# First-layer setup: splitting the scaling and three-part decomposition of the two head pairs between the Vector engine and GpSimd

A Trainium2 kernel in raw Bass, reviewed for correctness before it was run.

## The reference

~~~python
import numpy as np
import jax
import jax.numpy as jnp
def _softmax(x, axis=-1):
    return jax.nn.softmax(x, axis=axis)
def _gelu(x):
    return jax.nn.gelu(x, approximate=True)
def _silu(x):
    return jax.nn.silu(x)
def _sigmoid(x):
    return jax.nn.sigmoid(x)
def _layernorm(x, axis=-1, eps=1e-05):
    m = jnp.mean(x, axis=axis, keepdims=True)
    v = jnp.var(x, axis=axis, keepdims=True)
    return (x - m) / jnp.sqrt(v + eps)
def _scatter_add(tgt, idx, src, axis=0):
    return tgt.at[idx].add(src)
def _segment_sum(src, seg, n):
    return jax.ops.segment_sum(src, seg, n)
kernel_name = 'mk_gnn_resnorm_d4_gnn_r32_f0f7fb'
def setup_inputs(seed: int=0):
    np.random.seed(seed)
    _w = jnp.asarray
    def _rec_inputs():
        import jax
        import jax.numpy as jnp
        _gk = jax.random.key(seed)
        x = -0.0005121 + 1.001 * jax.random.normal(jax.random.fold_in(_gk, 1), (3125, 64), jnp.float32)
        _s = jax.random.randint(jax.random.fold_in(_gk, 2), (50000,), 0, 3125, jnp.int32)
        _d = jax.random.randint(jax.random.fold_in(_gk, 3), (50000,), 0, 3125, jnp.int32)
        _loop = jnp.arange(3125, dtype=jnp.int32)
        src = jnp.concatenate([_s, _d, _loop])
        dst = jnp.concatenate([_d, _s, _loop])
        _o = jnp.argsort(dst, stable=True)
        src = src[_o]
        dst = dst[_o]
        edge_attr_3 = 0.000438201 + 0.99985 * jax.random.normal(jax.random.fold_in(_gk, 12), (103125, 3), jnp.float32)
        edge_attr_32 = 0.000189758 + 1.00013 * jax.random.normal(jax.random.fold_in(_gk, 13), (103125, 32), jnp.float32)
        edge_attr_64 = -6.74381e-05 + 0.999835 * jax.random.normal(jax.random.fold_in(_gk, 14), (103125, 64), jnp.float32)
        edge_weight = jax.random.uniform(jax.random.fold_in(_gk, 16), (103125,), jnp.float32, 0.0, 0.999999)
        return (x, src, dst, edge_attr_3, edge_attr_32, edge_attr_64, edge_weight)
    x, src, dst, edge_attr_3, edge_attr_32, edge_attr_64, edge_weight = _rec_inputs()
    def _L0_gnn_setup():
        import jax, jax.numpy as jnp
        import numpy as np
        N_NODES = 50000
        N_EDGES = 15625
        FEAT = 64
        HEADS = 4
        key = jax.random.key(seed)
        ks = jax.random.split(key, 8)
        x = jax.random.normal(ks[0], (N_NODES, FEAT), jnp.float32)
        edge_index = jax.random.randint(ks[1], (2, N_EDGES), 0, N_NODES)
        edge_vec = jax.random.normal(ks[2], (N_EDGES, 3), jnp.float32)
        edge_len = jax.random.uniform(ks[3], (N_EDGES,), jnp.float32)
        w_proj = jax.random.normal(ks[4], (HEADS, FEAT, FEAT), jnp.float32) / np.float32(np.sqrt(FEAT))
        xav = np.float32(np.sqrt(6.0 / (HEADS + FEAT)))
        radial_score = jax.random.uniform(ks[5], (HEADS, FEAT), jnp.float32, -xav, xav)
        tangential_score = jax.random.uniform(ks[6], (HEADS, FEAT), jnp.float32, -xav, xav)
        radial_distance_scale = jnp.array(1.0, jnp.float32)
        w_out = jax.random.normal(ks[7], (FEAT, FEAT), jnp.float32) / np.float32(np.sqrt(FEAT))
        return {'x': x, 'edge_index': edge_index, 'edge_vec': edge_vec, 'edge_len': edge_len, 'w_proj': w_proj, 'radial_score': radial_score, 'tangential_score': tangential_score, 'radial_distance_scale': radial_distance_scale, 'w_out': w_out}
    _L0_gnn_all = _L0_gnn_setup()
    _L0_gnn_in = {k: v for k, v in _L0_gnn_all.items() if k in ('w_proj', 'radial_score', 'tangential_score', 'radial_distance_scale', 'w_out')}
    del _L0_gnn_all
    def _L1_gnn_setup():
        import jax, jax.numpy as jnp
        import numpy as np
        N, E, D = (3125, 50000, 64)
        L = 3
        EPS = 1e-05
        def _layer_norm(h, g, b):
            mu = jnp.mean(h, axis=-1, keepdims=True)
            var = jnp.var(h, axis=-1, keepdims=True)
            return (h - mu) * jax.lax.rsqrt(var + EPS) * g + b
        key = jax.random.key(seed)
        ks = jax.random.split(key, 8)
        s = 0.05
        return {'x': jax.random.normal(ks[0], (N, D), jnp.float32), 'edge_src': jax.random.randint(ks[1], (E,), 0, N, jnp.int32), 'edge_dst': jax.random.randint(ks[2], (E,), 0, N, jnp.int32), 'w_l': (jax.random.normal(ks[3], (L, D, D)) * s).astype(jnp.float32), 'b_l': jnp.zeros((L, D), jnp.float32), 'w_r': (jax.random.normal(ks[4], (L, D, D)) * s).astype(jnp.float32), 'gamma': jnp.ones((L, D), jnp.float32), 'beta': jnp.zeros((L, D), jnp.float32), 'w_res': (jax.random.normal(ks[5], (D, D)) * s).astype(jnp.float32), 'b_res': jnp.zeros((D,), jnp.float32), 'w_fc': (jax.random.normal(ks[6], (D, D)) * s).astype(jnp.float32), 'b_fc': jnp.zeros((D,), jnp.float32)}
    _L1_gnn_all = _L1_gnn_setup()
    _L1_gnn_in = {k: v for k, v in _L1_gnn_all.items() if k in ('w_l', 'b_l', 'w_r', 'gamma', 'beta', 'w_res', 'b_res', 'w_fc', 'b_fc')}
    del _L1_gnn_all
    def _L2_gnn_setup():
        import jax, jax.numpy as jnp
        import numpy as np
        import math
        N_NODES = 50000
        N_EDGES = 50000
        DIM = 64
        HEADS = 8
        EDGE_DIM = 32
        def graph_softmax(src, index, num_segments):
            smax = jax.ops.segment_max(src, index, num_segments=num_segments)
            smax = jnp.where(jnp.isfinite(smax), smax, 0.0)
            e = jnp.exp(src - smax[index])
            ssum = jax.ops.segment_sum(e, index, num_segments=num_segments) + 1e-12
            return e / ssum[index]
        key = jax.random.key(seed)
        ks = jax.random.split(key, 12)
        s = 1.0 / math.sqrt(DIM)
        se = 1.0 / math.sqrt(EDGE_DIM)
        return {'x': jax.random.normal(ks[0], (N_NODES, DIM), jnp.float32), 'edge_index': jax.random.randint(ks[1], (2, N_EDGES), 0, N_NODES), 'edge_attr': jax.random.normal(ks[2], (N_EDGES, EDGE_DIM), jnp.float32), 'WQ': jax.random.normal(ks[3], (DIM, DIM), jnp.float32) * s, 'bQ': jnp.zeros((DIM,), jnp.float32), 'WK': jax.random.normal(ks[4], (DIM, DIM), jnp.float32) * s, 'bK': jnp.zeros((DIM,), jnp.float32), 'WV': jax.random.normal(ks[5], (DIM, DIM), jnp.float32) * s, 'bV': jnp.zeros((DIM,), jnp.float32), 'WO': jax.random.normal(ks[6], (DIM, DIM), jnp.float32) * s, 'bO': jnp.zeros((DIM,), jnp.float32), 'We1': jax.random.normal(ks[7], (EDGE_DIM, EDGE_DIM), jnp.float32) * se, 'be1': jnp.zeros((EDGE_DIM,), jnp.float32), 'We2': jax.random.normal(ks[8], (EDGE_DIM, HEADS), jnp.float32) * se, 'be2': jnp.zeros((HEADS,), jnp.float32)}
    _L2_gnn_all = _L2_gnn_setup()
    _L2_gnn_in = {k: v for k, v in _L2_gnn_all.items() if k in ('WQ', 'bQ', 'WK', 'bK', 'WV', 'bV', 'WO', 'bO', 'We1', 'be1', 'We2', 'be2')}
    del _L2_gnn_all
    def _L3_gnn_setup():
        import jax, jax.numpy as jnp
        import numpy as np
        N_NODES = 50000
        N_EDGES = 1250000
        D_FEAT = 64
        key = jax.random.key(seed)
        k1, k2, k3 = jax.random.split(key, 3)
        x = jax.random.normal(k1, (N_NODES, D_FEAT), dtype=jnp.float32)
        edge_attr = jax.random.normal(k2, (N_EDGES, D_FEAT), dtype=jnp.float32)
        edge_index = jax.random.randint(k3, (2, N_EDGES), 0, N_NODES, dtype=jnp.int64)
        return {'x': x, 'edge_attr': edge_attr, 'edge_index': edge_index}
    _L3_gnn_all = _L3_gnn_setup()
    _L3_gnn_in = {k: v for k, v in _L3_gnn_all.items() if k in ()}
    del _L3_gnn_all
    return {'x': x, 'src': src, 'dst': dst, 'edge_attr_3': edge_attr_3, 'edge_attr_32': edge_attr_32, 'edge_attr_64': edge_attr_64, 'edge_weight': edge_weight, 'L0_gnn_w_proj': _L0_gnn_in['w_proj'], 'L0_gnn_radial_score': _L0_gnn_in['radial_score'], 'L0_gnn_tangential_score': _L0_gnn_in['tangential_score'], 'L0_gnn_radial_distance_scale': _L0_gnn_in['radial_distance_scale'], 'L0_gnn_w_out': _L0_gnn_in['w_out'], 'L1_gnn_w_l': _L1_gnn_in['w_l'], 'L1_gnn_b_l': _L1_gnn_in['b_l'], 'L1_gnn_w_r': _L1_gnn_in['w_r'], 'L1_gnn_gamma': _L1_gnn_in['gamma'], 'L1_gnn_beta': _L1_gnn_in['beta'], 'L1_gnn_w_res': _L1_gnn_in['w_res'], 'L1_gnn_b_res': _L1_gnn_in['b_res'], 'L1_gnn_w_fc': _L1_gnn_in['w_fc'], 'L1_gnn_b_fc': _L1_gnn_in['b_fc'], 'L2_gnn_WQ': _L2_gnn_in['WQ'], 'L2_gnn_bQ': _L2_gnn_in['bQ'], 'L2_gnn_WK': _L2_gnn_in['WK'], 'L2_gnn_bK': _L2_gnn_in['bK'], 'L2_gnn_WV': _L2_gnn_in['WV'], 'L2_gnn_bV': _L2_gnn_in['bV'], 'L2_gnn_WO': _L2_gnn_in['WO'], 'L2_gnn_bO': _L2_gnn_in['bO'], 'L2_gnn_We1': _L2_gnn_in['We1'], 'L2_gnn_be1': _L2_gnn_in['be1'], 'L2_gnn_We2': _L2_gnn_in['We2'], 'L2_gnn_be2': _L2_gnn_in['be2']}
def reference(x, src, dst, edge_attr_3, edge_attr_32, edge_attr_64, edge_weight, L0_gnn_w_proj, L0_gnn_radial_score, L0_gnn_tangential_score, L0_gnn_radial_distance_scale, L0_gnn_w_out, L1_gnn_w_l, L1_gnn_b_l, L1_gnn_w_r, L1_gnn_gamma, L1_gnn_beta, L1_gnn_w_res, L1_gnn_b_res, L1_gnn_w_fc, L1_gnn_b_fc, L2_gnn_WQ, L2_gnn_bQ, L2_gnn_WK, L2_gnn_bK, L2_gnn_WV, L2_gnn_bV, L2_gnn_WO, L2_gnn_bO, L2_gnn_We1, L2_gnn_be1, L2_gnn_We2, L2_gnn_be2):
    import jax
    import jax.numpy as jnp
    def _L0_gnn_ref(x, edge_index, edge_vec, edge_len, w_proj, radial_score, tangential_score, radial_distance_scale, w_out):
        import jax, jax.numpy as jnp
        import numpy as np
        N_NODES = 50000
        N_EDGES = 15625
        FEAT = 64
        HEADS = 4
        sender, receiver = (edge_index[0], edge_index[1])
        num_nodes = x.shape[0]
        proj = jnp.einsum('nf,hfg->nhg', x, w_proj)
        delta = proj[sender] - proj[receiver]
        radial_logits = jnp.einsum('ehf,hf->eh', delta, radial_score) - radial_distance_scale * edge_len[:, None]
        tangential_logits = jnp.einsum('ehf,hf->eh', delta, tangential_score)
        def seg_softmax_msg(logits):
            m = jax.ops.segment_max(logits, receiver, num_segments=num_nodes)
            e = jnp.exp(logits - m[receiver])
            s = jax.ops.segment_sum(e, receiver, num_segments=num_nodes)
            alpha = e / s[receiver]
            return jax.ops.segment_sum(alpha[:, :, None] * delta, receiver, num_segments=num_nodes)
        out = seg_softmax_msg(radial_logits) + seg_softmax_msg(tangential_logits)
        out = out.mean(axis=1)
        out = jnp.nan_to_num(out)
        return x + out @ w_out
    def _L1_gnn_ref(x, edge_src, edge_dst, w_l, b_l, w_r, gamma, beta, w_res, b_res, w_fc, b_fc):
        import jax, jax.numpy as jnp
        import numpy as np
        N, E, D = (3125, 50000, 64)
        L = 3
        EPS = 1e-05
        def _layer_norm(h, g, b):
            mu = jnp.mean(h, axis=-1, keepdims=True)
            var = jnp.var(h, axis=-1, keepdims=True)
            return (h - mu) * jax.lax.rsqrt(var + EPS) * g + b
        n = x.shape[0]
        deg = jax.ops.segment_sum(jnp.ones(edge_dst.shape, x.dtype), edge_dst, num_segments=n)
        inv_deg = jnp.where(deg > 0, 1.0 / jnp.maximum(deg, 1.0), 0.0)[:, None]
        for i in range(L):
            residual = x @ w_res + b_res if i == 0 else x
            agg = jax.ops.segment_sum(x[edge_src], edge_dst, num_segments=n) * inv_deg
            h = agg @ w_l[i] + b_l[i] + x @ w_r[i]
            h = jax.nn.relu(_layer_norm(h, gamma[i], beta[i]))
            x = h + residual
        return x @ w_fc + b_fc
    def _L2_gnn_ref(x, edge_index, edge_attr, WQ, bQ, WK, bK, WV, bV, WO, bO, We1, be1, We2, be2):
        import jax, jax.numpy as jnp
        import numpy as np
        import math
        N_NODES = 50000
        N_EDGES = 50000
        DIM = 64
        HEADS = 8
        EDGE_DIM = 32
        def graph_softmax(src, index, num_segments):
            smax = jax.ops.segment_max(src, index, num_segments=num_segments)
            smax = jnp.where(jnp.isfinite(smax), smax, 0.0)
            e = jnp.exp(src - smax[index])
            ssum = jax.ops.segment_sum(e, index, num_segments=num_segments) + 1e-12
            return e / ssum[index]
        num_nodes = x.shape[0]
        d_k = DIM // HEADS
        i, j = (edge_index[0], edge_index[1])
        Q = (x @ WQ + bQ).reshape(num_nodes, HEADS, d_k)
        K = (x @ WK + bK).reshape(num_nodes, HEADS, d_k)
        V = (x @ WV + bV).reshape(num_nodes, HEADS, d_k)
        query = Q[j]
        key = K[i]
        value = V[i]
        h = jax.nn.silu(edge_attr @ We1 + be1)
        bias = h @ We2 + be2
        scores = jnp.sum(query * key, axis=-1) / math.sqrt(d_k) + bias
        alpha = graph_softmax(scores, j, num_nodes)
        weighted = (alpha[..., None] * value).reshape(-1, DIM)
        attn_out = jax.ops.segment_sum(weighted, j, num_segments=num_nodes)
        return attn_out @ WO + bO
    def _L3_gnn_ref(x, edge_attr, edge_index):
        import jax, jax.numpy as jnp
        import numpy as np
        N_NODES = 50000
        N_EDGES = 1250000
        D_FEAT = 64
        src = edge_index[0]
        dst = edge_index[1]
        messages = x[src] + x[dst] + edge_attr
        out = jax.ops.segment_sum(messages, dst, num_segments=x.shape[0])
        return out
    edge_index = jnp.stack([src, dst])
    x = _layernorm(x + _L0_gnn_ref(x, edge_index, edge_attr_3, edge_weight, L0_gnn_w_proj, L0_gnn_radial_score, L0_gnn_tangential_score, L0_gnn_radial_distance_scale, L0_gnn_w_out), axis=-1)
    x = _layernorm(x + _L1_gnn_ref(x, src, dst, L1_gnn_w_l, L1_gnn_b_l, L1_gnn_w_r, L1_gnn_gamma, L1_gnn_beta, L1_gnn_w_res, L1_gnn_b_res, L1_gnn_w_fc, L1_gnn_b_fc), axis=-1)
    x = _layernorm(x + _L2_gnn_ref(x, edge_index, edge_attr_32, L2_gnn_WQ, L2_gnn_bQ, L2_gnn_WK, L2_gnn_bK, L2_gnn_WV, L2_gnn_bV, L2_gnn_WO, L2_gnn_bO, L2_gnn_We1, L2_gnn_be1, L2_gnn_We2, L2_gnn_be2), axis=-1)
    x = _layernorm(x + _L3_gnn_ref(x, edge_attr_64, edge_index), axis=-1)
    return x
_drawn_inputs = setup_inputs
def setup_inputs(seed=0):
    import zlib
    import numpy as np
    out = dict(_drawn_inputs(seed))
    spreads = {'L1_gnn_b_l': (0.0, 0.1),
     'L1_gnn_gamma': (1.0, 0.2),
     'L1_gnn_beta': (0.0, 0.1),
     'L1_gnn_b_res': (0.0, 0.1),
     'L1_gnn_b_fc': (0.0, 0.1),
     'L2_gnn_bQ': (0.0, 0.383),
     'L2_gnn_bK': (0.0, 0.8),
     'L2_gnn_bV': (0.0, 0.1),
     'L2_gnn_bO': (0.0, 0.1),
     'L2_gnn_be1': (0.0, 0.8),
     'L2_gnn_be2': (0.0, 0.8)}
    factors = {'edge_weight': 4.485}
    for name, (base, spread) in spreads.items():
        noise = np.random.default_rng([zlib.crc32(name.encode()), seed]).standard_normal(out[name].shape)
        drawn = base * np.exp(spread * noise) if base else spread * noise
        out[name] = jnp.asarray(drawn.astype(out[name].dtype))
    for name, factor in factors.items():
        out[name] = (out[name] * factor).astype(out[name].dtype)
    return out
~~~

## The kernel before

This version passed the check below.

Parts that the change does not touch are left out, as marked.

~~~python
import concourse.bass as bass
from concourse import mybir
from contextlib import ExitStack, contextmanager
F32 = mybir.dt.float32
BF16 = mybir.dt.bfloat16
F8 = mybir.dt.float8e4
F16 = mybir.dt.float16
I32 = mybir.dt.int32
ALU = mybir.AluOpType
ACT = mybir.ActivationFunctionType
AX = mybir.AxisListType.X
RMAX = bass.bass_isa.ReduceOp.max
P = 128
N, E, F = 3125, 103125, 64
NW = 25
NP = NW * P
FULLW, RESTW = N // P, N % P
H0, H2, DK = 4, 8, 8
A0 = 2 * H0
PAIR = 2 * F + 2
ROW0 = 2 * PAIR
TAN = PAIR + 1
ED = 32
U = 5
TILES = -(-E // P)
TAIL0 = TILES * P - E
G = 3
TURN = 2 * G
TT = TILES + TURN
CH = -(-TT // P)
HW = 2 * NW
Q, QN = 4, 16
KEY = NW * QN
BATCH = 2048
NB = -(-E // BATCH)
TURN_BIT, TILE_BIT = 15, 10
MOST_TURNS = -(-TILES // TURN)
assert NW * TILES < 1 << TURN_BIT and TT < 1 << TILE_BIT and NB == HW + 1
SUM_BANKS = 4
BANKS_IN_ROUND = (NW + 1) // 2
HALF = Q * QN
COUNTS = NW * NP // 2
TINY = 1e-30
WIDEST = 60.0
SMALLEST = 1e-20
MOST_EXACT = 15.0
EPS = 1e-5
BANK = 512
class Phase:
# ... lines 50 to 60 left out
    def sb(self, name, shape, dt=F32):
        return self.ctx.enter_context(self.nc.sbuf_tensor(f"{self.name}_{name}", shape, dt))
    def ps(self, name, shape, dt=F32):
        return self.ctx.enter_context(self.nc.psum_tensor(f"{self.name}_{name}", shape, dt))
    def sem(self, name):
        self.sems.append(self.nc.alloc_semaphore(f"{self.name}_{name}"))
# ... lines 67 to 86 left out
class Chain:
    def __init__(self, eng, sem, base=0):
        self.eng, self.sem, self.n, self.base = eng, sem, 0, base
    def __call__(self, ins):
# ... lines 91 to 93 left out
        return ins
def over(ap, n):
    return ap.unsqueeze(2).broadcast_to([ap.shape[0], ap.shape[1], n])
_IDENT = {}
def node_linear(nc, ph, tag, src, weights, fin, fout, bias, dst, scale=None):
    with (ph(nc, tag) if callable(ph) else Phase(nc, tag)) as ph:
# ... lines 100 to 106 left out
        with nc.Block() as block:
# ... lines 108 to 128 left out
            def _(act):
                act.sem_inc(s_turned, 1)
                act.sem_inc(s_out_ps, 1)
                with act.Fori(0, NW // U) as i:
                    act.wait_ge(s_turned_ps, i + 2)
                    act.wait_ge(s_out_ps, i + 1)
                    act.copy(turned[0:fin, :, :], turned_ps[0:fin, 0:U, :]).then_inc(s_turned, 1)
            @block.vector
            def _(dve):
# ... lines 138 to 166 left out
def build(nc, a, out):
    with Phase(nc, "all") as whole:
        sb, sem = whole.sb, whole.sem
        def dram(name, shape, dt=F32):
            return nc.dram_tensor(name, shape, dt).ap()
# ... lines 172 to 277 left out
        def edge_sums(ph, tag, table, weights, out, tables, iotas):
# ... lines 279 to 287 left out
            with Phase(nc, tag) as px:
# ... lines 289 to 291 left out
                with nc.Block() as block:
# ... lines 293 to 304 left out
                    def _(dve):
# ... lines 306 to 308 left out
                        def body(w, t, v, end):
# ... lines 310 to 312 left out
                            dve.tensor_scalar(rel[:, :], dst_f[:, bass.ds(t, 1)],
                                              starts[:, bass.ds(w, 1)], None, ALU.subtract).then_inc(s_steps, 1)
                            dve.wait_ge(s_steps, n + 1)
                            dve.tensor_scalar(into[:, :], iota[:, :], rel[:, 0:1], None, ALU.is_equal).then_inc(s_steps, 1)
# ... lines 317 to 347 left out
        def subtract_largest(ph, tag, scores, target, dst_f, iotas):
# ... lines 349 to 356 left out
            with Phase(nc, tag) as px:
                s_steps, s_low, s_top, s_steps2, s_seen, s_matched = (
                    px.sem(n) for n in ("s_steps", "s_low", "s_top", "s_steps2", "s_seen", "s_matched"))
                def match(dve, w, t, s, n):
                    dve.tensor_scalar(rel[:, :], dst_f[:, bass.ds(t, 1)],
                                      starts[:, bass.ds(w, 1)], None, ALU.subtract).then_inc(s, 1)
                    dve.wait_ge(s, n)
                    dve.tensor_scalar(into[:, :], iota[:, :], rel[:, 0:1], None, ALU.is_equal).then_inc(s, 1)
                    dve.wait_ge(s, n + 1)
                with nc.Block() as block:
# ... lines 367 to 375 left out
                    def _(dve):
                        def before(w):
                            dve.memset(largest[:, :, :], -3e38)
                        def body(w, t, v, end):
# ... lines 380 to 384 left out
                            dve.copy_predicated(spread_out[:, :, :], into[:, :].bitcast(I32).unsqueeze(1).broadcast_to([P, A0, P]),
                                                over(score[:, :], P)).then_inc(s_steps, 1)
                            dve.wait_ge(s_steps, n + 3)
                            dve.sem_inc(s_low, 1)
# ... lines 389 to 391 left out
                        def again(w, t, v, end):
# ... lines 393 to 399 left out
                            of = target[:, bass.ds(t, 1), :].squeeze(1)
                            dve.tensor_tensor(of, of, shift[:, :], ALU.subtract).then_inc(s_steps2, 1)
                            dve.wait_ge(s_steps2, n + 5)
                        loop_windows(dve, body, before, again=again)
        with Phase(nc, "first") as first:
# ... lines 405 to 409 left out
            with Borrowed(nc, "setup", flat) as ph:
                x_in = ph.sb("x_in", [P, NW, F])
                lens = ph.sb("lens", [P, TT])
                with Borrowed(nc, "strips", flat, ph.at) as pt:
                    FULL = TILES // P * P
                    REST = TILES - FULL - 1
# ... lines 416 to 444 left out
                    with nc.Block() as block:
# ... lines 446 to 480 left out
                        def _(dve):
# ... lines 482 to 484 left out
                            dve.memset(nil[:, :, :], 0.0).then_inc(s_zero, 1)
                            dve.memset(x_in[:, NW - 1, :], 0.0).then_inc(s_zero, 1)
                            step = Chain(dve, s_ch)
                            dve.wait_ge(s_ld, 144)
# ... lines 489 to 498 left out
                            def by_tile(ap):
                                return ap.unsqueeze(1).broadcast_to([P, CH, HW * Q])
                            step(dve.tensor_tensor(touch[0], over(ends[:, 0, :], HW * Q), by_tile(strip[:, 0, :]), ALU.is_ge))
                            step(dve.tensor_tensor(touch[1], over(ends[:, 1, :], HW * Q), by_tile(strip[:, 1, :]), ALU.is_le))
                            step(dve.tensor_tensor(touch[0], touch[0], touch[1], ALU.mult))
                            for n in range(2):
                                step(dve.tensor_tensor(touch[1 + n], touch[0], over(tile_f[:, n, :], HW * Q), ALU.mult))
                            step(dve.tensor_reduce(reach[:, 0, :], touch[1].rearrange("p c w -> p w c"), AX, ALU.max))
                            dve.tensor_reduce(reach[:, 1, :], touch[2].rearrange("p c w -> p w c"), AX, ALU.max).then_inc(s_reach, 1)
# ... lines 508 to 521 left out
                            step(dve.tensor_scalar(lo, reach_all[:, 1, :], -1.0, float(TILES), ALU.mult, ALU.add))
                            step(dve.tensor_tensor(strip[:, 3, :], top, lo, ALU.subtract))
                            step(dve.tensor_reduce(half[:, 0, :], strip[:, 3, :].rearrange("p (w q) -> p w q", q=Q), AX, ALU.max))
                            step(dve.tensor_scalar(half[:, 0, :], half[:, 0, :], 1.0, 1.0, ALU.max, ALU.add))
# ... lines 526 to 534 left out
                            step(dve.tensor_scalar(rlo_half[:, 1, :], win[:, 2, :], float(TILES), None, ALU.min))
                            step(dve.tensor_tensor(win[:, 3, :], win[:, 1, :], win[:, 2, :], ALU.subtract))
                            step(dve.tensor_tensor(above[:, :, :], over(win[:, 3, :], MOST_TURNS),
                                                   sixes[:, :].unsqueeze(1).broadcast_to([P, NW, MOST_TURNS]), ALU.is_gt))
                            step(dve.tensor_reduce(win[:, 4, :], above[:, :, :], AX, ALU.add))
# ... lines 540 to 547 left out
                            by_strip = lo.rearrange("p (w q) -> p w q", q=Q)
                            step(dve.tensor_tensor(by_strip, by_strip, over(half[:, 1, :], Q), ALU.min))
                            step(dve.memset(half[:, 1, :], 1.0))
                            step(dve.tensor_tensor_scan(half[:, 2, :], half[:, 1, :], half[:, 0, :], 0.0, ALU.mult, ALU.add))
                            step(dve.tensor_tensor(half[:, 3, :], half[:, 2, :], half[:, 0, :], ALU.subtract))
                            step(dve.tensor_copy(half_i[:, 0:2, :], half[:, 2:4, :]))
                            step(dve.tensor_scalar(half_i[:, 2, :], half_i[:, 0, :], TURN_BIT, None, ALU.logical_shift_left))
# ... lines 555 to 564 left out
                            step(dve.tensor_copy(turns_of[0:1, 1, 0:HW], half_i[0:1, 0, :]))
                            step(dve.tensor_scalar(rlo_i[:, :], rlo_i[:, :], TILE_BIT, None, ALU.logical_shift_left))
                            step(dve.tensor_tensor(rlo_i[:, 0:HW], rlo_i[:, 0:HW], los[:, 3, :], ALU.bitwise_or))
                            step(dve.tensor_copy(turns_of[0:1, 2, :], rlo_i[0:1, :]))
                            step(dve.memset(turns_of[0:1, 1, HW:HW + 1], 0))
                            step(dve.tensor_scalar(win[:, 0, :], win[:, 0, :], float(TILES - 1), None, ALU.min))
                            step(dve.tensor_tensor(win[:, 1, :], win[:, 1, :], win[:, 0, :], ALU.subtract))
                            step(dve.tensor_scalar(win[:, 1, :], win[:, 1, :], 1.0, None, ALU.max))
                            step(dve.memset(win[:, 2, :], 1.0))
                            step(dve.tensor_tensor_scan(win[:, 3, :], win[:, 2, :], win[:, 1, :], 0.0, ALU.mult, ALU.add))
                            step(dve.tensor_tensor(win[:, 4, :], win[:, 3, :], win[:, 1, :], ALU.subtract))
                            step(dve.tensor_copy(win_i[:, 0, :], win[:, 0, :]))
                            step(dve.tensor_copy(win_i[:, 1:3, :], win[:, 3:5, :]))
                            step(dve.tensor_scalar(win_i[:, 2, :], win_i[:, 2, :], TILE_BIT, None, ALU.logical_shift_left))
                            step(dve.tensor_tensor(visits[0:1, 0, :], win_i[0:1, 2, :], win_i[0:1, 0, :], ALU.bitwise_or))
                            step(dve.tensor_copy(visits[0:1, 1, :], win_i[0:1, 1, :]))
                        @block.tensor
                        def _(pe):
                            pe.wait_ge(s_f, 1)
                            pe.wait_ge(s_pool, 8)
                            for n in range(3):
                                for c in range(CH):
                                    last = nc.tensor.transpose(turn_ps[:, n, c * P:(c + 1) * P], row[:, n, c * P:(c + 1) * P],
                                                               ident[:, :])
                            last.then_inc(s_turned, 1)
                        @block.scalar
                        def _(act):
                            act.wait_ge(s_turned, 1)
                            act.copy(src_i[:, :], turn_ps[:, 0, 0:TT]).then_inc(s_copied, 1)
                            act.copy(dst_f[:, :], turn_ps[:, 1, 0:TT]).then_inc(s_copied, 1)
                            act.copy(lens[:, :], turn_ps[:, 2, 0:TT]).then_inc(s_copied, 1)
                w_proj = ph.sb("w_proj", [F, H0, F])
                score = ph.sb("score", [F, 2, H0 * F])
                prod = ph.sb("prod", [F, H0, F])
                u = ph.sb("u", [F, A0])
                neg_c = ph.sb("neg_c", [P, 1])
                logits = ph.sb("logits", [P, NW, A0])
                top = ph.sb("top", [P, 2, A0 + 1])
                top_all = ph.sb("top_all", [P, 2, A0 + 1])
                spread = ph.sb("spread", [P, A0 + 1])
                rows = ph.sb("rows", [P, NW, ROW0])
                factor_r = ph.sb("factor_r", [P, NW, H0])
                factor_t = ph.sb("factor_t", [P, NW, H0])
                s_ld, s_ch, s_less, s_exp, s_rows = (ph.sem(n) for n in ("s_ld", "s_ch", "s_less", "s_exp", "s_rows"))
                s_top, s_all, s_st, s_neg = ph.sem("s_top"), ph.sem("s_all"), ph.sem("s_st"), ph.sem("s_neg")
                s_part, s_cast = ph.sem("s_scaled"), ph.sem("s_parts")
                def head_part(k, n):
                    return parts0[:, k * NW:(k + 1) * NW, n, :]
                with nc.Block() as block:
                    @block.sync
                    def _(sp):
                        sp.dma_start(w_proj[:, :, :], a["L0_gnn_w_proj"].rearrange("h f g -> f h g")).then_inc(s_ld, 16)
                        for n, name in enumerate(("L0_gnn_radial_score", "L0_gnn_tangential_score")):
                            sp.dma_start(score[:, n], a[name].rearrange("h f -> (h f)").partition_broadcast(F)).then_inc(s_ld, 16)
                        sp.dma_start(neg_c[:, :], a["L0_gnn_radial_distance_scale"].partition_broadcast(P)).then_inc(s_ld, 16)
                        with nc.allow_non_contiguous_dma("rows"):
                            sp.dma_start(x_in[:, 0:FULLW, :], by_node(a["x"][0:FULLW * P])).then_inc(s_ld, 16)
                            sp.dma_start(x_in[0:RESTW, FULLW, :], a["x"][FULLW * P:N]).then_inc(s_ld, 16)
                        sp.wait_ge(s_ld, 96)
                    @block.vector
                    def _(dve):
                        step = Chain(dve, s_ch)
                        dve.wait_ge(s_ld, 96)
                        for n in range(2):
                            step(dve.tensor_tensor(prod[:, :, :], w_proj[:, :, :], score[:, n].rearrange("p (h f) -> p h f", f=F), ALU.mult))
                            step(dve.tensor_reduce(u[:, n * H0:(n + 1) * H0], prod[:, :, :], AX, ALU.add))
                        step(dve.tensor_scalar(neg_c[:, :], neg_c[:, :], -1.0, None, ALU.mult))
                        step(dve.tensor_scalar(lens[:, :], lens[:, :], neg_c[:, 0:1], None, ALU.mult))
                node_linear(nc, lambda nc, tag: Borrowed(nc, tag, flat, ph.at), "l0", x_in, u[:, :], F, A0, None, logits)
                with nc.Block() as block:
                    @block.sync
                    def _(sp):
                        sp.wait_ge(s_less, 1)
                        with nc.allow_non_contiguous_dma("table rows"):
                            sp.dma_start(by_node(logits_kept), logits[:, :, :]).then_inc(s_st, 16)
                        sp.wait_ge(s_exp, 3)
                        sp.dma_start(factor_kept, factor_t[:, :, :]).then_inc(s_st, 16)
                        sp.wait_ge(s_rows, 1)
                        sp.dma_start(by_node(table0), rows[:, :, :]).then_inc(s_st, 16)
                        sp.wait_ge(s_st, 48)
                    @block.gpsimd
                    def _(pool):
                        pool.wait_ge(s_top, 1)
                        pool.partition_all_reduce(top_all[:, :, :].rearrange("p a n -> p (a n)"),
                                                  top[:, :, :].rearrange("p a n -> p (a n)"), P, RMAX).then_inc(s_all, 1)
                    @block.vector
                    def _(dve):
                        step = Chain(dve, s_neg)
                        by_head = logits[:, :, :].rearrange("p w h -> p h w")
                        step(dve.tensor_reduce(top[:, 0, 0:A0], by_head, AX, ALU.max))
                        step(dve.tensor_reduce(top[:, 1, 0:A0], by_head, AX, ALU.min))
                        step(dve.tensor_reduce(top[:, 0, A0:A0 + 1], lens[:, :], AX, ALU.max))
                        step(dve.tensor_reduce(top[:, 1, A0:A0 + 1], lens[:, :], AX, ALU.min))
                        dve.tensor_scalar(top[:, 1, :], top[:, 1, :], -1.0, None, ALU.mult).then_inc(s_top, 1)
                        dve.wait_ge(s_all, 1)
                        dve.tensor_tensor(logits[:, :, :], logits[:, :, :],
                                          top_all[:, 0, 0:A0].unsqueeze(1).broadcast_to([P, NW, A0]), ALU.subtract).then_inc(s_less, 1)
                        dve.tensor_scalar(lens[:, :], lens[:, :], top_all[:, 0, A0:A0 + 1], None, ALU.subtract).then_inc(s_less, 1)
                        step(dve.tensor_tensor(spread[:, :], top_all[:, 0, :], top_all[:, 1, :], ALU.add))
                        step(dve.tensor_scalar(spread[:, 0:H0], spread[:, 0:H0], spread[:, A0:A0 + 1], None, ALU.add))
                        step(dve.tensor_reduce(wide0[:, :], spread[:, 0:A0], AX, ALU.max))
                        dve.wait_ge(s_exp, 3)
                        for k in range(H0):
                            c0 = k // 2 * PAIR + k % 2 * F
                            step(dve.tensor_tensor(rows[:, :, c0:c0 + F], x_in[:, :, :], over(factor_r[:, :, k], F), ALU.mult))
                        step(dve.tensor_copy(rows[:, :, 2 * F:PAIR], factor_r[:, :, 0:2]))
                        dve.tensor_copy(rows[:, :, PAIR + 2 * F:ROW0], factor_r[:, :, 2:4]).then_inc(s_rows, 1)
                        for k in range(2):
                            for h in range(2):
                                dve.tensor_tensor(scaled[:, k, :, h * F:(h + 1) * F], x_in[:, :, :], over(factor_t[:, :, 2 * k + h], F), ALU.mult)
                            dve.tensor_copy(scaled[:, k, :, 2 * F:PAIR], factor_t[:, :, 2 * k:2 * k + 2])
                            dve.memset(scaled[:, k, :, PAIR:TAN], 1.0).then_inc(s_part, 1)
                        for n in range(2):
                            for k in range(2):
                                dve.wait_ge(s_cast, 2 * n + k + 1)
                                dve.tensor_tensor(scaled[:, k, :, :], scaled[:, k, :, :], head_part(k, n), ALU.subtract).then_inc(s_part, 1)
                        dve.memset(last_block[:, :, :], 0.0).then_inc(s_part, 1)
                    @block.scalar
                    def _(act):
                        act.wait_ge(s_less, 2)
                        act.activation(factor_r[:, :, :], logits[:, :, 0:H0], ACT.Exp).then_inc(s_exp, 1)
                        act.activation(factor_t[:, :, :], logits[:, :, H0:A0], ACT.Exp).then_inc(s_exp, 1)
                        act.activation(weight[:, :], lens[:, :], ACT.Exp).then_inc(s_exp, 1)
                        for n in range(3):
                            for k in range(2):
                                act.wait_ge(s_part, 2 * n + k + 1)
                                act.copy(head_part(k, n), scaled[:, k, :, :]).then_inc(s_cast, 1)
            with Phase(nc, "edges0") as ph:
                no_rows = ph.sb("no_rows", [P, P], F16)
                ramp = ph.sb("ramp", [P, KEY], F16)
                places = ph.sb("places", [P, P], BF16)
                nodes = ph.sb("nodes", [P, P])
                strip_key = ph.sb("strip_key", [P, Q])
                idx = ph.sb("idx", [P, 2 * TURN], I32)
                rows = ph.sb("rows", [P, 2 * TURN, ROW0])
                low = ph.sb("low", [P, 2, Q, P], BF16)
                cell = ph.sb("cell", [P, 2, Q, KEY], BF16)
                into_w = ph.sb("into_w", [P, 2, G, P])
                attr = ph.sb("attr", [P, 4, P])
                attr_t = ph.sb("attr_t", [P, 4, P])
                hidden = ph.sb("hidden", [P, 4, P])
                bias_out = ph.sb("bias_out", [P, 4, 4 * H2])
                most_new = ph.sb("most_new", [P, 4 * H2])
                w1 = ph.sb("w1", [P, P])
                w2 = ph.sb("w2", [P, 4 * H2])
                b1 = ph.sb("b1", [P, 1])
                radial_out = ph.sb("radial_out", [P, ROW0])
                cells_ps = ph.ps("cells_ps", [P, Q, BANK])
                radial_ps = ph.ps("radial_ps", [P, BANK])
                tan_ps = ph.ps("tan_ps", [P, BANK])
                attr_ps = ph.ps("attr_ps", [P, 4, P])
                bias_ps = attr_ps
                hidden_ps = ph.ps("hidden_ps", [P, 4, P])
                over_bias = ph.sb("over_bias", [P, 1])
                over_now = ph.sb("over_now", [P, 2])
                s_over_read, s_seen_pe = ph.sem("s_over_read"), ph.sem("s_seen_pe")
                s_tan, s_tan_read, s_kept, s_over, s_seen_fp8 = (
                    ph.sem(n) for n in ("s_tan", "s_tan_read", "s_counts_kept", "s_over", "s_seen_fp8"))
                s_w, s_zero, s_iota, s_strip, s_idx, s_seen, s_fro, s_into, s_half, s_landed = (
                    ph.sem(n) for n in ("s_w", "s_zero", "s_iota", "s_strip", "s_idx", "s_seen", "s_one_hots", "s_into",
                                        "s_half_done", "s_landed"))
                s_attr, s_attr_ps, s_attr_t, s_hid_ps, s_hid, s_bias_ps, s_bias, s_most, s_bias_st = (
                    ph.sem(n) for n in ("s_attr", "s_attr_ps", "s_attr_t", "s_hidden_ps", "s_hidden", "s_bias_ps", "s_bias",
                                        "s_most", "s_bias_stored"))
                s_evac, s_radial, s_radial_st, s_seen_act = (
                    ph.sem(n) for n in ("s_cells_read", "s_radial_read", "s_radial_stored", "s_seen_act"))
                s_seen_dve, s_most_all = ph.sem("s_seen_dve"), ph.sem("s_most_all")
                s_rows = [ph.sem(f"s_rows{g}") for g in range(4)]
                def attr_rows(first_edge):
                    return a["edge_attr_32"][first_edge, :].rearrange("(s p j) f -> p s (j f)", p=P, j=4)
                def bias_rows(first_row):
                    return bias_kept[first_row, :].rearrange("(s p j) h -> p s (j h)", p=P, j=4)
                with nc.Block() as block:
# ... lines 738 to 773 left out
                    def _(dve):
# ... lines 775 to 782 left out
                        def read_tan(n, col):
                            dve.wait_ge(s_tan, n + 1)
                            dve.sem_inc(s_seen_dve, 1)
                            dve.tensor_reduce(tans[:, col, :].squeeze(1), tan_ps[:, 0:3 * TAN].rearrange("p (n c) -> p c n", n=3), AX,
                                              ALU.add).then_inc(s_tan_read, 1)
                        def read_over(n, other):
# ... lines 789 to 855 left out
                    def _(pe):
# ... lines 857 to 889 left out
                        pe.wait_ge(s_w, 16 * 12)
                        nc.tensor.matmul(tan_ps[:, 0:3 * TAN], no_rows[:, :], ramp[:, 0:3 * TAN], start=True, stop=True).then_inc(s_tan, 1)
                        with pe.Fori(0, NW) as w:
                            for side in range(2):
# ... lines 894 to 927 left out
                    def _(act):
# ... lines 929 to 933 left out
                        def keep_attr(m):
                            act.wait_ge(s_attr_ps, m + 1)
                            act.copy(attr_t[:, :, :], attr_ps[:, :, :]).then_inc(s_attr_t, 1)
                        def silu(m):
                            act.wait_ge(s_hid_ps, m + 1)
                            act.wait_ge(s_bias_ps, m + 1)
                            act.activation(hidden[:, :, :], hidden_ps[:, :, :], ACT.Silu, bias=b1[:, 0:1]).then_inc(s_hid, 1)
                        def keep_bias(m, first_row):
                            act.wait_ge(s_bias_ps, m + 1)
                            act.wait_ge(s_most, m + 1)
                            act.wait_ge(s_bias_st, 16 * m + 16)
                            act.copy(bias_out[:, :, :], bias_ps[:, :, 0:4 * H2]).then_inc(s_bias, 1)
                            act.wait_ge(s_bias, m + 2)
                            act.dma_start(bias_rows(first_row), bias_out[:, :, :]).then_inc(s_bias_st, 16)
# ... lines 948 to 954 left out
                        with act.Fori(0, NW) as w:
                            for side in range(2):
# ... lines 957 to 967 left out
                                if side == 1:
                                    act.wait_ge(s_radial_st, 16 * w + 16)
                                    act.copy(radial_out[:, :], radial_ps[:, 0:ROW0]).then_inc(s_radial, 1)
                                    act.wait_ge(s_radial, w + 2)
                                    act.dma_start(radial[bass.ds(w, 1)].squeeze(0), radial_out[:, :]).then_inc(s_radial_st, 16)
# ... lines 973 to 979 left out
                                if side == 1:
                                    act.dma_start(flat[:, bass.ds(w * (COUNTS // NW), COUNTS // NW)],
                                                  this_block[:, :, :].rearrange("p c d -> p (c d)")).then_inc(s_kept, 16)
                                    act.wait_ge(s_tan, 2 * w + 3)
                                    act.dma_start(last_block[:, :, :], this_block[:, :, :]).then_inc(s_kept, 16)
                        keep_attr(HW)
                        silu(HW)
# ... lines 987 to 1011 left out
        with Phase(nc, "heads") as first:
            mean = first.sb("mean", [P, NW, F])
            w_out = first.sb("w_out", [F, F])
            with Phase(nc, "heads0") as ph:
# ... lines 1016 to 1039 left out
                GR = NW // U
# ... lines 1041 to 1043 left out
                with nc.Block() as block:
# ... lines 1045 to 1069 left out
                    def _(act):
                        def keep_msg(g):
                            act.wait_ge(s_mps, g + 1)
                            if g:
                                act.wait_ge(s_mean, g)
                            act.copy(msg_t[:, :, :], msg_ps[:, 0:2 * U, :]).then_inc(s_msg_t, 1)
                        def keep_mean(g):
                            act.wait_ge(s_mean, g + 1)
                            act.activation(mean[:, blocks(g), :], mean_ps[:, 0:U * F].rearrange("p (u f) -> p u f", f=F), ACT.Copy,
                                           scale=1.0 / H0).then_inc(s_mean_sb, 1)
                        def keep_turned(g):
                            act.wait_ge(s_tps, g + 1)
                            if g:
                                act.wait_ge(s_lin, g)
                            act.copy(y_t[:, :, :], turned_ps[0:F, 0:U, :]).then_inc(s_y_t, 1)
                        for n in range(GR + 2):
                            if n < GR:
# ... lines 1087 to 1192 left out
            def exact_first_layer():
                with Borrowed(nc, "exact0", flat) as ph:
# ... lines 1195 to 1249 left out
                    with nc.Block() as block:
# ... lines 1251 to 1254 left out
                        def _(act):
                            act.wait_ge(s_neg, 1)
                            act.activation(score[:, :, :], score[:, :, :], ACT.Exp).then_inc(s_exp, 1)
                    edge_sums(ph, "sums0", a["x"], score, sums, tables, iotas)
                    with nc.Block() as block:
# ... lines 1260 to 1473 left out
        with Phase(nc, "attention") as layer:
# ... lines 1475 to 1477 left out
            with Phase(nc, "rounds") as ph:
# ... lines 1479 to 1510 left out
                GR = NW // U
                LR = 3 * GR
# ... lines 1513 to 1525 left out
                with nc.Block() as block:
# ... lines 1527 to 1543 left out
                    def _(act):
# ... lines 1545 to 1553 left out
                        for m in range(LR):
# ... lines 1555 to 1557 left out
                            if r:
                                act.wait_ge(s_h, m - GR + 1)
                            act.copy(cat[:, :, F:2 * F], group(h if r else x, g)).then_inc(s_own, 1)
                            act.wait_ge(s_tps, m + 1)
                            if m:
                                act.wait_ge(s_lin, m)
                            act.copy(turned[:, :, :], turned_ps[:, 0:U, :]).then_inc(s_turned, 1)
                        act.wait_ge(s_init, 4)
                        for of, g in tail:
                            n = place[of, g]
                            act.wait_ge(s_tps, n + 1)
                            act.wait_ge(s_lin, n)
                            act.copy(turned[0:F, :, :], turned_ps[0:F, 0:U, :]).then_inc(s_turned, 1)
                            if of == "kvq":
                                act.wait_ge(s_lin, n + 1)
# ... lines 1573 to 1575 left out
                                for u in range(U):
                                    act.copy(kvq[:, g % 2, u, :], sum_slot(sum_ps, 0, u)).then_inc(s_kvq, 1)
                    @block.gpsimd
                    def _(pool):
# ... lines 1580 to 1584 left out
                    def _(pe):
# ... lines 1586 to 1606 left out
                        for r in range(3):
                            for g in range(GR):
                                pe.wait_ge(s_part, r * GR + g + 1)
                                for w in range(2 * SUM_BANKS):
                                    dense_block(pe, sum_ps, r, w, range(g * U, (g + 1) * U), ring[r % 2], s_sum, s_out)
# ... lines 1612 to 1652 left out
                    def _(dve):
                        step = Chain(dve, s_ch)
                        step(dve.tensor_scalar(inv_deg[:, :], deg[:, :], 1.0, None, ALU.max))
                        for g in range(GR):
                            split_group(step, dve, group4(parts, g), tmp[:, :, :], group(x, g)).then_inc(s_part, 1)
                            dve.wait_ge(s_part, g + 1)
                            if g == 0:
                                step(dve.reciprocal(inv_deg[:, :], inv_deg[:, :]))
# ... lines 1661 to 1678 left out
                        def layer_norm(m):
# ... lines 1680 to 1696 left out
                            if r < 2:
                                split_group(step, dve, group4(ring[(r + 1) % 2], g), tmp[:, :, :], group(h, g)).then_inc(s_part, 1)
                                dve.wait_ge(s_part, GR + m + 1)
                        for m in range(LR):
                            means(m)
# ... lines 1702 to 1752 left out
            def attend(tag, clamped):
                with Phase(nc, tag) as ph:
# ... lines 1755 to 1781 left out
                    SC = 2 if clamped else 1
# ... lines 1783 to 1787 left out
                    with nc.Block() as block:
# ... lines 1789 to 1830 left out
                        def _(dve):
# ... lines 1832 to 1868 left out
                            def weigh(v, g):
                                h, mine = g % 2, rows[:, g * G:(g + 1) * G, F:2 * F]
                                dve.wait_ge(s_exp, 4 * v + g + 1)
                                dve.tensor_tensor(values[:, h, :, 0:F].rearrange("p j (h d) -> p j h d", d=DK),
                                                  mine.rearrange("p j (h d) -> p j h d", d=DK),
# ... lines 1874 to 1906 left out
                        def _(act):
# ... lines 1908 to 1910 left out
                            def copy_turned(v, g):
                                act.wait_ge(s_t, 4 * v + g + 3)
                                act.wait_ge(s_q, 4 * v + g + 1)
                                act.copy(into_t[:, g % 2], t_ps[:, g % 2, 0:G * P].rearrange("p (j n) -> p j n", n=P)).then_inc(s_tc, 1)
                            copy_turned(0, 0)
                            copy_turned(0, 1)
                            with act.Fori(0, NW) as w:
                                cum, end, hw = of_window(act, w)
                                with act.Fori(cum, end) as v:
                                    for g in range(4):
# ... lines 1921 to 1924 left out
                                        act.activation(values[:, g % 2, :, F:F + H2], score[:, g % 2].rearrange("p (j h) -> p j h", h=H2),
                                                       ACT.Exp).then_inc(s_exp, 1)
                                act.wait_ge(s_half, 4 * end + 2)
                                act.copy(attn[:, bass.ds(w, 1), :].squeeze(1), acc[:, 0:F + H2])
                                act.wait_ge(s_sum_st, 16 * w + 16)
                                act.copy(sums[:, :], acc[:, F + H2:2 * F + H2]).then_inc(s_free, 1)
                                act.wait_ge(s_free, w + 2)
                                act.dma_start(edge_sum[bass.ds(w, 1)].squeeze(0), sums[:, :]).then_inc(s_sum_st, 16)
# ... lines 1933 to 2070 left out
            with Phase(nc, "last") as ph:
# ... lines 2072 to 2090 left out
                GR = NW // U
                s_deg1 = ph.sem("s_deg1")
                with nc.Block() as block:
# ... lines 2094 to 2108 left out
                    def _(act):
                        for g in range(GR):
                            act.wait_ge(s_tps, g + 1)
                            if g:
                                act.wait_ge(s_lin, g)
                            act.copy(turned[0:F, :, :], turned_ps[0:F, 0:U, :]).then_inc(s_turned, 1)
                    @block.gpsimd
                    def _(pool):
# ... lines 2117 to 2122 left out
                        for g in range(GR):
# ... lines 2124 to 2126 left out
                            pool.wait_ge(s_x, g + 1)
                            pool.tensor_tensor(prod[:, :, :], x[:, bs, :], over(deg1[:, bs], F), ALU.mult).then_inc(s_deg1, 1)
                            pool.wait_ge(s_deg1, g + 2)
                            pool.tensor_tensor(extra[:, bs, :], extra[:, bs, :], prod[:, :, :], ALU.add).then_inc(s_extra, 1)
# ... lines 2131 to 2133 left out
                    def _(pe):
# ... lines 2135 to 2150 left out
                        for g in range(GR):
                            pe.wait_ge(s_part, g + 1)
                            for w in range(2 * SUM_BANKS):
                                dense_block(pe, sum_ps, 0, w, range(g * U, (g + 1) * U), parts, s_sum, s_out)
# ... lines 2155 to 2157 left out
                    def _(dve):
# ... lines 2159 to 2166 left out
                        def new_x(g):
# ... lines 2168 to 2171 left out
                            dve.wait_ge(s_x, g + 1)
                            split_group(step, dve, parts[:, bs, :, :], tmp[:, :, :], x[:, bs, :]).then_inc(s_part, 1)
                            dve.wait_ge(s_part, g + 1)
                        shares(0)
                        for g in range(GR):
# ... lines 2177 to 2221 left out
def kernel(**inputs):
# ... lines 2223 to 2227 left out
    for name in inputs:
# ... lines 2229 to 2234 left out
        args[name] = nc.dram_tensor("in_" + name, arr.shape, mybir.dt.from_np(arr.dtype), kind="ExternalInput").ap()
    out = nc.dram_tensor("out", (N, F), F32, kind="ExternalOutput").ap()
# ... lines 2237 to 2240 left out
~~~

## The change

The setup block multiplies the node features by the tangential softmax factors for two pairs of heads, then splits each product into three narrow parts that ScalarE casts and another engine subtracts. All the scaling and subtracting used to run on the Vector engine, after it had built the table rows. The change gives pair 1 to GpSimd, which is idle after its all-reduce, and keeps pair 0 on the Vector engine. Each pair gets its own two semaphores, and ScalarE serves pair 1 first because it is ready earlier.

~~~diff
--- before.py
+++ after.py
@@ -606,9 +606,17 @@
                 factor_r = ph.sb("factor_r", [P, NW, H0])
                 factor_t = ph.sb("factor_t", [P, NW, H0])
                 s_ld, s_ch, s_less, s_exp, s_rows = (ph.sem(n) for n in ("s_ld", "s_ch", "s_less", "s_exp", "s_rows"))
                 s_top, s_all, s_st, s_neg = ph.sem("s_top"), ph.sem("s_all"), ph.sem("s_st"), ph.sem("s_neg")
-                s_part, s_cast = ph.sem("s_scaled"), ph.sem("s_parts")
+                s_part, s_cast = [ph.sem(f"s_scaled{k}") for k in range(2)], [ph.sem(f"s_parts{k}") for k in range(2)]
+                def scale_pair(eng, k, done):
+                    for h in range(2):
+                        eng.tensor_tensor(scaled[:, k, :, h * F:(h + 1) * F], x_in[:, :, :], over(factor_t[:, :, 2 * k + h], F), ALU.mult)
+                    eng.tensor_copy(scaled[:, k, :, 2 * F:PAIR], factor_t[:, :, 2 * k:2 * k + 2])
+                    eng.memset(scaled[:, k, :, PAIR:TAN], 1.0).then_inc(done, 1)
+                def take_part(eng, k, n):
+                    eng.wait_ge(s_cast[k], n + 1)
+                    eng.tensor_tensor(scaled[:, k, :, :], scaled[:, k, :, :], head_part(k, n), ALU.subtract).then_inc(s_part[k], 1)
                 def head_part(k, n):
                     return parts0[:, k * NW:(k + 1) * NW, n, :]
                 with nc.Block() as block:
                     @block.sync
@@ -646,8 +654,12 @@
                     def _(pool):
                         pool.wait_ge(s_top, 1)
                         pool.partition_all_reduce(top_all[:, :, :].rearrange("p a n -> p (a n)"),
                                                   top[:, :, :].rearrange("p a n -> p (a n)"), P, RMAX).then_inc(s_all, 1)
+                        pool.wait_ge(s_exp, 2)
+                        scale_pair(pool, 1, s_part[1])
+                        for n in range(2):
+                            take_part(pool, 1, n)
                     @block.vector
                     def _(dve):
                         step = Chain(dve, s_neg)
                         by_head = logits[:, :, :].rearrange("p w h -> p h w")
@@ -668,28 +680,22 @@
                             c0 = k // 2 * PAIR + k % 2 * F
                             step(dve.tensor_tensor(rows[:, :, c0:c0 + F], x_in[:, :, :], over(factor_r[:, :, k], F), ALU.mult))
                         step(dve.tensor_copy(rows[:, :, 2 * F:PAIR], factor_r[:, :, 0:2]))
                         dve.tensor_copy(rows[:, :, PAIR + 2 * F:ROW0], factor_r[:, :, 2:4]).then_inc(s_rows, 1)
-                        for k in range(2):
-                            for h in range(2):
-                                dve.tensor_tensor(scaled[:, k, :, h * F:(h + 1) * F], x_in[:, :, :], over(factor_t[:, :, 2 * k + h], F), ALU.mult)
-                            dve.tensor_copy(scaled[:, k, :, 2 * F:PAIR], factor_t[:, :, 2 * k:2 * k + 2])
-                            dve.memset(scaled[:, k, :, PAIR:TAN], 1.0).then_inc(s_part, 1)
+                        scale_pair(dve, 0, s_part[0])
                         for n in range(2):
-                            for k in range(2):
-                                dve.wait_ge(s_cast, 2 * n + k + 1)
-                                dve.tensor_tensor(scaled[:, k, :, :], scaled[:, k, :, :], head_part(k, n), ALU.subtract).then_inc(s_part, 1)
-                        dve.memset(last_block[:, :, :], 0.0).then_inc(s_part, 1)
+                            take_part(dve, 0, n)
+                        dve.memset(last_block[:, :, :], 0.0)
                     @block.scalar
                     def _(act):
                         act.wait_ge(s_less, 2)
                         act.activation(factor_r[:, :, :], logits[:, :, 0:H0], ACT.Exp).then_inc(s_exp, 1)
                         act.activation(factor_t[:, :, :], logits[:, :, H0:A0], ACT.Exp).then_inc(s_exp, 1)
                         act.activation(weight[:, :], lens[:, :], ACT.Exp).then_inc(s_exp, 1)
                         for n in range(3):
-                            for k in range(2):
-                                act.wait_ge(s_part, 2 * n + k + 1)
-                                act.copy(head_part(k, n), scaled[:, k, :, :]).then_inc(s_cast, 1)
+                            for k in (1, 0):
+                                act.wait_ge(s_part[k], n + 1)
+                                act.copy(head_part(k, n), scaled[:, k, :, :]).then_inc(s_cast[k], 1)
             with Phase(nc, "edges0") as ph:
                 no_rows = ph.sb("no_rows", [P, P], F16)
                 ramp = ph.sb("ramp", [P, KEY], F16)
                 places = ph.sb("places", [P, P], BF16)
~~~

## The check

The check is the build for the chip, then a run in the instruction-level simulator with its race detector on. The run must end, and the outputs must be finite and agree with the reference within bounds. The ways it can end:

A. it passes
B. a data race: two accesses to the same memory (SBUF, PSUM or DRAM) that nothing orders, a PSUM bank conflict among them
C. a semaphore race: a wait that different increments can meet, or an increment or clear that is not ordered with a wait and can change what the wait sees
D. deadlock or hang: instructions wait on each other for ever, whether the build finds the cycle, the simulator stops, or the run times out
E. NaN or inf turns up in an output or on the way
F. wrong values: finite, but they differ from the reference by more than the check allows
G. a read of memory that was never written or still holds another tile's data, or an access out of bounds
H. the build refuses the kernel: no space, an operand or instruction that the hardware rules do not allow, or a check of the builder such as low-precision accumulation
I. the chip stops the program with an error

## The review, before the run

**Start of the GpSimd work.** `pool.wait_ge(s_exp, 2)` precedes `scale_pair(pool, 1, s_part[1])`. ScalarE raises `s_exp` in program order: `factor_r`, then `factor_t`, then `weight`. A value of 2 therefore covers `factor_t`, the only tensor of this block that GpSimd reads here. `x_in` was filled in earlier blocks and is only read here, by the Vector engine too. The store of `factor_t` to `factor_kept` is also only a read.

**`scaled`.** The Vector engine writes `scaled[:, 0]` and GpSimd writes `scaled[:, 1]`, which are disjoint bytes in each partition. Within `scale_pair` the four writes cover columns 0:64, 64:128, 128:130 and 130:131. All 131 columns are written, and none of the four reads another's output.

Only the closing `memset` carries an increment. The Vector engine used this form in the version that passed. On GpSimd each core takes instructions in order, so every core has finished its products when the `memset` completes. The Trainium skill's GPSIMD Engine Reference warns about a Pool instruction reading partitions that another core wrote. Here each core rereads its own partitions, and only after a semaphore round trip through ScalarE.

**Counts.** `s_part[k]` rises to 1 from scaling, then to 2 and 3 from `take_part`. ScalarE waits for `n + 1`, that is 1, 2, 3. `s_cast[k]` rises to 3, and `take_part` waits for 1 and 2. Each semaphore has one incrementing engine, so no wait can be met by another pair's progress.

**Reuse of `scaled[:, k]`.** The in-place subtraction for part n waits for `s_cast[k] >= n + 1`, so ScalarE has finished reading the old value and writing `head_part(k, n)`. ScalarE's next read waits for `s_part[k] >= n + 2`. Read and overwrite are ordered both ways.

**Deadlock.** All three `s_exp` increments precede ScalarE's first wait on `s_part[1]`. GpSimd needs only `s_exp` and its own casts. ScalarE then waits for pair 0, which the Vector engine produces after the rows without needing pair 1. The order `(1, 0)` closes no cycle.

**`last_block`.** Its `memset` lost `.then_inc(s_part, 1)`. Formerly that was the seventh increment, while ScalarE's largest wait was 2*2 + 1 + 1 = 6, so nobody waited for it. The end of the block already had to order this write before the next phase, as it did for the last two ScalarE casts. The `memset` now runs after `s_cast[0] >= 2`, and ScalarE serves pair 1 first, so `(1, 1)` is cast by then. GpSimd may still be subtracting in `scaled[:, 1]`, but ScalarE's last reads of `scaled` already overlapped this `memset`, so the two cannot share storage.

**Earlier start of pair 1.** GpSimd can now write `scaled[:, 1]` while the Vector engine still handles `spread` and `rows` and ScalarE still reads `lens`. Those have their own allocations in the setup phase, except `scaled` itself, whose declaration is not shown. An alias with a buffer still live here would be a race, though nothing suggests one.

**Operands and build.** Everything is in SBUF. A multiply with a step-0 inner dimension already runs on GpSimd in the last phase. The subtraction mixes fp32 with the type of `parts0` and writes fp32. Two more semaphores are allocated in a short phase. `head_part` is defined after `take_part` but before any call.

**Numerics.** The operations and their order within each pair are unchanged. Only the engine differs.

**Least trusted place.** It is the GpSimd `scale_pair`, where one increment on the `memset` stands for three earlier unsignalled writes. The unsignalled `last_block` memset, ordered only by the block's end, comes next. Both rest on in-order completion and on the closing barrier, and the earlier version relied on the same rules.

Chances: A 83%, B 7%, C 2%, D 2%, E 1%, F 1%, G 1%, H 3%, I 0%.

Forecast: A.

## The result

The version passed the check. It also gave the right result on a Trainium2 chip.

## Why

**Handing `factor_t` to GpSimd.** The new reader waits with `pool.wait_ge(s_exp, 2)`. ScalarE raises `s_exp` on `factor_r`, then `factor_t`, then `weight`, so the second increment belongs to the tensor that `scale_pair` reads. A wait for 1 would let GpSimd read `factor_t` while ScalarE was still writing it.

**Where that wait stands.** In GpSimd's code, `partition_all_reduce` with its `s_all` increment comes first and the new wait second. ScalarE's `Exp` calls stand behind `act.wait_ge(s_less, 2)`. The Vector engine raises `s_less` only after `dve.wait_ge(s_all, 1)`. With the new wait placed above the all-reduce, GpSimd would wait for ScalarE, ScalarE for the Vector engine, and the Vector engine for GpSimd. That variant was not run. As written, the all-reduce is already past and no cycle forms.

**One semaphore per pair.** The old `s_part` took 2 + 4 + 1 = 7 increments, all from the Vector engine, so its value named an exact step. With two producers on it, a value of 1 could have come from either pair, and ScalarE could have cast a pair not yet scaled. The lists `s_part` and `s_cast` remove that. Each `s_part[k]` gets 1 + 2 = 3 increments from one engine, and ScalarE waits for 1, 2, 3. Each `s_cast[k]` gets 3 from ScalarE, and `take_part` waits for 1 and 2.

**Reusing `scaled` in place.** `eng.wait_ge(s_cast[k], n + 1)` holds the subtraction until ScalarE has read part n's input and written `head_part(k, n)`. ScalarE's next copy of that pair waits for `s_part[k]` to reach n + 2, which that subtraction raises. Waiting for `n` in `take_part` would have let GpSimd overwrite `scaled[:, 1]` while ScalarE was reading it.

**One signal for four writes.** Only the `memset` in `scale_pair` carries an increment. The Trainium skill's GPSIMD Engine Reference says that an instruction completes when all eight cores are done, and that a core starts the next instruction after its share of the previous one. By that account the last instruction's completion should cover the three before it, though the page does not say so outright. The page's hazard, reading another core's partitions from the preceding instruction, does not arise. The four writes use disjoint columns, and every operation works partition by partition. An increment on the first product instead would have let ScalarE read unfinished columns.

**The dropped increment.** The `last_block` memset used to supply the seventh count, but ScalarE waited for at most 2*2 + 1 + 1 = 6. No wait loses its partner.

**Earlier writes.** GpSimd now fills `scaled[:, 1]`, and ScalarE fills `head_part(1, 0)`, possibly while the Vector engine still works on `spread` and `rows`. Had `scaled` or `parts0` shared bytes with a buffer live at that time, the new overlap could have been a race. The declarations are left out, but the race detector passed the run.

**Numbers.** Each pair keeps the same operations in the same order, so only the engine differs. The simulator run agreed with the reference within bounds, and the chip gave the right result.

**What is not settled.** No timing is shown, so nothing says whether the move saves time. The code that ends the block and frees the semaphores is left out, so the ordering of `last_block` against the next phase rests on the passing run.

## On a chip

A simulator pass leaves open how eight unsynchronised GpSimd cores behave on silicon, where the Trainium skill's GPSIMD Engine Reference reports stale reads between consecutive Pool instructions that cross cores. Here the code that the change adds has no such cross-core read, and the version also gave the right result on a Trainium2 chip. That is one reported result and says nothing about timing.

## The review in hindsight

The forecast was right. The deciding step was the count per semaphore: "Each semaphore has one incrementing engine, so no wait can be met by another pair's progress." Together with the two-way ordering of `scaled[:, k]`, it closes the main new danger, two producers feeding one consumer.

The review also checked that the removed increment had no waiter, by setting seven increments against a largest wait of 6.

One real gap lies in "Earlier start of pair 1". It considers only `scaled` as a buffer now touched sooner. ScalarE's write to `head_part(1, 0)` moves forward too, since `act.wait_ge(s_part[k], n + 1)` for k = 1 no longer sits behind the Vector engine's `rows`. `parts0` deserved the same aliasing question. Its declaration is left out, so only the question could have been put, and the run showed no race.

The deadlock paragraph says GpSimd "needs only `s_exp` and its own casts" but does not say that the new wait must stand after the all-reduce, which is what keeps the cycle open.

## What to carry to other kernels

When part of one engine's work moves to a second engine, give each producer its own semaphore, then recount increments and waits for each one separately. Follow the chain of waits behind the new engine's first wait, and place that wait after any signal of the same engine on which the chain depends. List every buffer that is now written earlier, including those written by the consumer that starts sooner, and ask what else is live at that time. On GpSimd, also check that no instruction reads partitions which another core wrote in an earlier Pool instruction, unless a wait that covers that instruction or an explicit drain stands between them.
